# Order of the tensor engine's expert work around the last transposes of the third layer norm, with a semaphore declaration removed

A Trainium2 kernel in raw Bass, reviewed for correctness before it was run.

## The reference

~~~python
import numpy as np
import jax
import jax.numpy as jnp
def _softmax(x, axis=-1):
    return jax.nn.softmax(x, axis=axis)
def _gelu(x):
    return jax.nn.gelu(x, approximate=True)
def _silu(x):
    return jax.nn.silu(x)
def _sigmoid(x):
    return jax.nn.sigmoid(x)
def _layernorm(x, axis=-1, eps=1e-05):
    m = jnp.mean(x, axis=axis, keepdims=True)
    v = jnp.var(x, axis=axis, keepdims=True)
    return (x - m) / jnp.sqrt(v + eps)
def _scatter_add(tgt, idx, src, axis=0):
    return tgt.at[idx].add(src)
def _segment_sum(src, seg, n):
    return jax.ops.segment_sum(src, seg, n)
kernel_name = 'mk_perceiver_d1_seqx_r2_55089e'
def setup_inputs(seed: int=0):
    np.random.seed(seed)
    _w = jnp.asarray
    def _rec_inputs():
        import jax
        import jax.numpy as jnp
        _rk = jax.random.key(seed)
        x = 7.22e-05 + 1 * jax.random.normal(jax.random.fold_in(_rk, 1), (1, 512, 512), jnp.float32)
        _lenS = 512 - jax.random.randint(jax.random.fold_in(_rk, 7), (1,), 0, max(1, 512 // 4) + 1, jnp.int32)
        _lenS2 = 8192 - jax.random.randint(jax.random.fold_in(_rk, 8), (1,), 0, max(1, 8192 // 4) + 1, jnp.int32)
        _ctx_1024P = jax.random.normal(jax.random.fold_in(_rk, 11), (1, 16, 512), jnp.float32)
        _ctx_1024c = jax.random.dirichlet(jax.random.fold_in(_rk, 511), 0.3 * jnp.ones((16,), jnp.float32), (1, 8192))
        _ctx_1024t = jnp.einsum('bsk,bkd->bsd', _ctx_1024c, _ctx_1024P)
        _ctx_1024t = _ctx_1024t * jax.lax.rsqrt(jnp.mean(jnp.square(_ctx_1024t)) + 1e-12) * 0.953939
        ctx_1024 = 4.13588e-05 + 0.999923 * (_ctx_1024t + 0.3 * jax.random.normal(jax.random.fold_in(_rk, 611), (1, 8192, 512), jnp.float32))
        return (x, ctx_1024)
    x, ctx_1024 = _rec_inputs()
    def _L0_xattn_setup():
        import jax, jax.numpy as jnp
        import numpy as np
        D_MODEL = 512
        NHEAD = 16
        key = jax.random.key(seed)
        ks = jax.random.split(key, 11)
        B, S, D = (4, 1024, D_MODEL)
        scale = 1.0 / np.sqrt(D)
        inp = {'q': jax.random.normal(ks[0], (B, S, D), jnp.float32), 'k': jax.random.normal(ks[1], (B, S, D), jnp.float32), 'v': jax.random.normal(ks[2], (B, S, D), jnp.float32), 'Wq': jax.random.normal(ks[3], (D, D), jnp.float32) * scale, 'bq': jnp.zeros((D,), jnp.float32), 'Wk': jax.random.normal(ks[4], (D, D), jnp.float32) * scale, 'bk': jnp.zeros((D,), jnp.float32), 'Wv': jax.random.normal(ks[5], (D, D), jnp.float32) * scale, 'bv': jnp.zeros((D,), jnp.float32), 'Wo': jax.random.normal(ks[6], (D, D), jnp.float32) * scale, 'bo': jnp.zeros((D,), jnp.float32)}
        return inp
    _L0_xattn_all = _L0_xattn_setup()
    _L0_xattn_in = {k: v for k, v in _L0_xattn_all.items() if k in ('Wq', 'bq', 'Wk', 'bk', 'Wv', 'bv', 'Wo', 'bo')}
    del _L0_xattn_all
    def _L0_attn_setup():
        import jax, jax.numpy as jnp
        import numpy as np
        DIM = 512
        HEADS = 16
        DHEAD = DIM // HEADS
        EPS_NORM = 1e-06
        EPS_DEN = 1e-06
        def rmsnorm(x, w):
            xf = x.astype(jnp.float32)
            return (w * xf * jax.lax.rsqrt(jnp.mean(xf * xf, axis=-1, keepdims=True) + EPS_NORM)).astype(x.dtype)
        key = jax.random.key(seed)
        ks = jax.random.split(key, 6)
        b, n = (4, 2048)
        x = jax.random.normal(ks[0], (b, n, DIM), dtype=jnp.float32)
        W_qkv = jax.random.normal(ks[1], (DIM, 3 * DIM), dtype=jnp.float32) * DIM ** (-0.5)
        qn_w = jnp.ones((DIM,), dtype=jnp.float32)
        kn_w = jnp.ones((DIM,), dtype=jnp.float32)
        W_out = jax.random.normal(ks[2], (DIM, DIM), dtype=jnp.float32) * DIM ** (-0.5)
        b_out = jnp.zeros((DIM,), dtype=jnp.float32)
        return {'x': x, 'W_qkv': W_qkv, 'qn_w': qn_w, 'kn_w': kn_w, 'W_out': W_out, 'b_out': b_out}
    _L0_attn_all = _L0_attn_setup()
    _L0_attn_in = {k: v for k, v in _L0_attn_all.items() if k in ('W_qkv', 'qn_w', 'kn_w', 'W_out', 'b_out')}
    del _L0_attn_all
    def _L0_ffn_setup():
        import jax, jax.numpy as jnp
        import numpy as np
        from jax import lax
        H = 512
        E = 8
        E_MLP = E - 4
        TOP_K = 2
        I = 256
        KC = 4
        SHARED_SCALE = 1.0
        key = jax.random.key(seed)
        ks = jax.random.split(key, 8)
        B, S = (4, 2048)
        s_h = 1.0 / np.sqrt(H)
        s_i = 1.0 / np.sqrt(I)
        return {'hidden_states': jax.random.normal(ks[0], (B, S, H), dtype=jnp.float32), 'Wr': jax.random.normal(ks[1], (H, E), dtype=jnp.float32) * s_h, 'router_bias': jnp.zeros((E,), dtype=jnp.float32), 'Wg': jax.random.normal(ks[2], (E_MLP, H, I), dtype=jnp.float32) * s_h, 'Wu': jax.random.normal(ks[3], (E_MLP, H, I), dtype=jnp.float32) * s_h, 'Wd': jax.random.normal(ks[4], (E_MLP, I, H), dtype=jnp.float32) * s_i, 'conv_w': jax.random.normal(ks[5], (KC, 1, H), dtype=jnp.float32) * (1.0 / np.sqrt(KC)), 'conv_b': jnp.zeros((H,), dtype=jnp.float32)}
    _L0_ffn_all = _L0_ffn_setup()
    _L0_ffn_in = {k: v for k, v in _L0_ffn_all.items() if k in ('Wr', 'router_bias', 'Wg', 'Wu', 'Wd', 'conv_w', 'conv_b')}
    del _L0_ffn_all
    return {'x': x, 'ctx_1024': ctx_1024, 'L0_xattn_Wq': _L0_xattn_in['Wq'], 'L0_xattn_bq': _L0_xattn_in['bq'], 'L0_xattn_Wk': _L0_xattn_in['Wk'], 'L0_xattn_bk': _L0_xattn_in['bk'], 'L0_xattn_Wv': _L0_xattn_in['Wv'], 'L0_xattn_bv': _L0_xattn_in['bv'], 'L0_xattn_Wo': _L0_xattn_in['Wo'], 'L0_xattn_bo': _L0_xattn_in['bo'], 'L0_attn_W_qkv': _L0_attn_in['W_qkv'], 'L0_attn_qn_w': _L0_attn_in['qn_w'], 'L0_attn_kn_w': _L0_attn_in['kn_w'], 'L0_attn_W_out': _L0_attn_in['W_out'], 'L0_attn_b_out': _L0_attn_in['b_out'], 'L0_ffn_Wr': _L0_ffn_in['Wr'], 'L0_ffn_router_bias': _L0_ffn_in['router_bias'], 'L0_ffn_Wg': _L0_ffn_in['Wg'], 'L0_ffn_Wu': _L0_ffn_in['Wu'], 'L0_ffn_Wd': _L0_ffn_in['Wd'], 'L0_ffn_conv_w': _L0_ffn_in['conv_w'], 'L0_ffn_conv_b': _L0_ffn_in['conv_b']}
def reference(x, ctx_1024, L0_xattn_Wq, L0_xattn_bq, L0_xattn_Wk, L0_xattn_bk, L0_xattn_Wv, L0_xattn_bv, L0_xattn_Wo, L0_xattn_bo, L0_attn_W_qkv, L0_attn_qn_w, L0_attn_kn_w, L0_attn_W_out, L0_attn_b_out, L0_ffn_Wr, L0_ffn_router_bias, L0_ffn_Wg, L0_ffn_Wu, L0_ffn_Wd, L0_ffn_conv_w, L0_ffn_conv_b):
    import jax
    import jax.numpy as jnp
    def _L0_xattn_ref(q, k, v, Wq, bq, Wk, bk, Wv, bv, Wo, bo):
        import jax, jax.numpy as jnp
        import numpy as np
        D_MODEL = 512
        NHEAD = 16
        qp = jnp.einsum('bsd,ed->bse', q, Wq) + bq
        kp = jnp.einsum('bsd,ed->bse', k, Wk) + bk
        vp = jnp.einsum('bsd,ed->bse', v, Wv) + bv
        scale = 1.0 / np.sqrt(D_MODEL / NHEAD)
        scores = jnp.einsum('bqd,bkd->bqk', qp, kp) * scale
        attn = jax.nn.softmax(scores, axis=-1)
        out = jnp.einsum('bqk,bkd->bqd', attn, vp)
        return jnp.einsum('bsd,ed->bse', out, Wo) + bo
    def _L0_attn_ref(x, W_qkv, qn_w, kn_w, W_out, b_out):
        import jax, jax.numpy as jnp
        import numpy as np
        DIM = 512
        HEADS = 16
        DHEAD = DIM // HEADS
        EPS_NORM = 1e-06
        EPS_DEN = 1e-06
        def rmsnorm(x, w):
            xf = x.astype(jnp.float32)
            return (w * xf * jax.lax.rsqrt(jnp.mean(xf * xf, axis=-1, keepdims=True) + EPS_NORM)).astype(x.dtype)
        b, n, _ = x.shape
        qkv = x @ W_qkv
        q, k, v = jnp.split(qkv, 3, axis=-1)
        q = rmsnorm(q, qn_w)
        k = rmsnorm(k, kn_w)
        def split_heads(t):
            return t.reshape(b, n, HEADS, DHEAD).transpose(0, 2, 1, 3)
        q, k, v = map(split_heads, (q, k, v))
        q = jax.nn.relu(q).astype(jnp.float32)
        k = jax.nn.relu(k).astype(jnp.float32)
        v = v.astype(jnp.float32)
        kv = jnp.einsum('bhnd,bhne->bhde', k, v)
        out = jnp.einsum('bhnd,bhde->bhne', q, kv)
        k_sum = k.sum(axis=2)
        normalizer = jnp.einsum('bhnd,bhd->bhn', q, k_sum) + EPS_DEN
        out = out / normalizer[..., None]
        out = out.transpose(0, 2, 1, 3).reshape(b, n, DIM)
        return out @ W_out + b_out
    def _L0_ffn_ref(hidden_states, Wr, router_bias, Wg, Wu, Wd, conv_w, conv_b):
        import jax, jax.numpy as jnp
        import numpy as np
        from jax import lax
        H = 512
        E = 8
        E_MLP = E - 4
        TOP_K = 2
        I = 256
        KC = 4
        SHARED_SCALE = 1.0
        B, S, Hd = hidden_states.shape
        T = B * S
        x = hidden_states.reshape(T, Hd)
        scores = jax.nn.sigmoid(x @ Wr)
        _, idx = lax.top_k(scores + router_bias, TOP_K)
        w = jnp.take_along_axis(scores, idx, axis=-1)
        w = w / (jnp.sum(w, axis=-1, keepdims=True) + 1e-09)
        cw = jnp.zeros((T, E), dtype=x.dtype).at[jnp.arange(T)[:, None], idx].add(w)
        g = jnp.einsum('th,ehi->tei', x, Wg)
        u = jnp.einsum('th,ehi->tei', x, Wu)
        hid = jax.nn.silu(g) * u
        mlp_out = jnp.einsum('tei,eih->teh', hid, Wd)
        routed = jnp.einsum('te,teh->th', cw[:, :E_MLP], mlp_out)
        routed = routed + cw[:, E_MLP:E_MLP + 1] * x
        routed = routed + cw[:, E_MLP + 2:E_MLP + 3] * x
        routed = routed + cw[:, E_MLP + 3:E_MLP + 4] * jax.nn.relu(x)
        routed = routed.reshape(B, S, Hd)
        shared = lax.conv_general_dilated(hidden_states, conv_w, window_strides=(1,), padding=[(KC - 1, 0)], dimension_numbers=('NHC', 'HIO', 'NHC'), feature_group_count=Hd) + conv_b
        return routed + SHARED_SCALE * shared
    x = x + _L0_xattn_ref(_layernorm(x, axis=-1), ctx_1024, ctx_1024, L0_xattn_Wq, L0_xattn_bq, L0_xattn_Wk, L0_xattn_bk, L0_xattn_Wv, L0_xattn_bv, L0_xattn_Wo, L0_xattn_bo)
    x = x + _L0_attn_ref(_layernorm(x, axis=-1), L0_attn_W_qkv, L0_attn_qn_w, L0_attn_kn_w, L0_attn_W_out, L0_attn_b_out)
    x = x + _L0_ffn_ref(_layernorm(x, axis=-1), L0_ffn_Wr, L0_ffn_router_bias, L0_ffn_Wg, L0_ffn_Wu, L0_ffn_Wd, L0_ffn_conv_w, L0_ffn_conv_b)
    return x
_drawn_inputs = setup_inputs
def setup_inputs(seed=0):
    import zlib
    import numpy as np
    out = dict(_drawn_inputs(seed))
    spreads = {'L0_xattn_bq': (0.0, 0.1),
     'L0_xattn_bk': (0.0, 0.8),
     'L0_xattn_bv': (0.0, 0.1),
     'L0_xattn_bo': (0.0, 0.1),
     'L0_attn_qn_w': (1.0, 0.6),
     'L0_attn_kn_w': (1.0, 0.6),
     'L0_attn_b_out': (0.0, 0.1),
     'L0_ffn_router_bias': (0.0, 0.1),
     'L0_ffn_conv_b': (0.0, 0.1)}
    factors = {}
    for name, (base, spread) in spreads.items():
        noise = np.random.default_rng([zlib.crc32(name.encode()), seed]).standard_normal(out[name].shape)
        drawn = base * np.exp(spread * noise) if base else spread * noise
        out[name] = jnp.asarray(drawn.astype(out[name].dtype))
    for name, factor in factors.items():
        out[name] = (out[name] * factor).astype(out[name].dtype)
    return out
~~~

## The kernel before

This version passed the check below.

Parts that the change does not touch are left out, as marked.

~~~python
from contextlib import ExitStack
import concourse.bass as bass
from concourse import mybir
ALU = mybir.AluOpType
ACT = mybir.ActivationFunctionType
AX = mybir.AxisListType
F32 = mybir.dt.float32
F32R = mybir.dt.float32r
P = 128
D = 512
C = D // P
T = 512
TT = T // P
KEYS = 8192
KB = 512
NB = KEYS // KB
KC = KB // P
STEPS = NB * TT
GROUP = 2 * TT
GROUPS = STEPS // GROUP
HALF = T // 2
SCALE = float(D // 16) ** -0.5
LN_EPS = 1e-5
RMS_EPS = 1e-6
DEN_EPS = 1e-6
TOP_EPS = 1e-9
DH = 32
HG = P // DH
VW = P + HG
E = 8
EM = 4
HID = 256
IC = HID // P
M = EM * IC
TAPS = 4
WARM = 10
KEEP_WARM = 4
PAD = TAPS - 1
LOWEST = -3.0e38
ARENA = 184
PIECE = C * HID
PIECES = [("g", 0), ("u", 0), ("g", 1), ("u", 1), ("d", 0), ("g", 2), ("u", 2), ("d", 1), ("g", 3), ("u", 3),
          ("d", 2), ("d", 3)]
COLS = {}
NCOLS = 0
# ... lines 46 to 48 left out
ROWS = {"bo": (0, D), "kn": (D, 2 * D), "b_out": (2 * D, 3 * D), "rb": (3 * D, 3 * D + E)}
NROWS = 3 * D + E
def perceiver_block(nc, x, ctx_t, ctx_n, wq_t, wk_in, wv_t, wo_t, wqkv_in, wout_in, pieces, cols_in, rows_in, out):
    with ExitStack() as stack:
        def sb(name, shape, dt=F32, on=stack):
            return on.enter_context(nc.sbuf_tensor(name, shape, dt))
        def sem(name):
            return stack.enter_context(nc.semaphore(name))
        bank = stack.enter_context(nc.psum_tensor("bank", [P, 8, 512], F32))
# ... lines 58 to 62 left out
        stats = sb("stats", [P, TT, 6])
        mv = sb("mv", [P, TT, 2])
        var = sb("var", [P, TT])
        std = sb("std", [P, TT])
        rstd = sb("rstd", [P, TT])
        ones = sb("ones", [P, 1])
        shift = sb("shift", [P, TT])
        arena = sb("arena", [P, ARENA * 256])
        base = nc.sbuf_base - ARENA * 1024
        def col(name, i):
            a = COLS[name] + i
            return cols[:, a:a + 1]
        def row(name):
            a, b = ROWS[name]
            return rows[:, a:b]
        def at(kib, name, shape, dt=F32):
            size = 4
            for n in shape[1:]:
                size *= n
            assert kib * 1024 + size <= ARENA * 1024
            return nc.alloc_sbuf_tensor_at(name, shape, dt, offset=base + int(kib * 1024))
        def parts(kib, name, shape):
            size = 4
            for n in shape[1:]:
                size *= n
            return at(kib, name + "_h", shape, F32R), at(kib + size / 1024, name + "_l", shape, F32R)
        xT = parts(0, "xT", [P, C, T])
        wq = parts(16, "wq", [P, C, D])
        wk = parts(32, "wk", [P, C, D])
        wq_raw = at(144, "wq_raw", [P, C, D])
        wk_raw = at(152, "wk_raw", [P, C, D])
        qT = parts(112, "qT", [P, C, T])
        qb = at(164, "qb", [P, C, T])
        wv_raw = at(0, "wv_raw", [P, C, D])
        wo_raw = at(8, "wo_raw", [P, C, D])
        wv = parts(16, "wv", [P, C, D])
        wo = parts(32, "wo", [P, C, D])
        qk = parts(48, "qk", [P, C, T])
        raw_t = [at(64 + 8 * b, f"raw_t{b}", [P, C, KB]) for b in range(2)]
        raw_n = [at(80 + 8 * b, f"raw_n{b}", [P, KC, D]) for b in range(2)]
        ct = [parts(96 + 16 * b, f"ct{b}", [P, C, KB]) for b in range(2)]
        cn = [parts(128 + 16 * b, f"cn{b}", [P, KC, D]) for b in range(2)]
        probs = [at(160 + 2 * b, f"probs{b}", [P, KB]) for b in range(2)]
        pt = [parts(164 + 4 * b, f"pt{b}", [P, KC, P]) for b in range(2)]
        acc = xn
        small = at(175.5, "small", [P, 11 * TT])
        def stat(n, width=1):
            return small[:, n * TT:(n + width) * TT]
        run_max = stat(0, 2).rearrange("p (m t) -> p m t", m=2)
        block_max, neg_max, exp_bias, key_bias, alpha, row_sum, den, inv_den = (stat(n) for n in range(2, 10))
        kvmask = at(172.5, "kvmask", [P, VW])
        lower = at(173.25, "lower", [P, E, E])
        wr = parts(175.6875, "wr", [P, C, E])
        wqkv = [ct[0], cn[0], ct[1]]
        wout = cn[1]
        vT = parts(48, "vT", [P, C, T])
        square = at(48, "square", [P, D])
        qs = at(64, "qs", [P, TT, D])
        ks = at(72, "ks", [P, TT, D])
        vs = at(80, "vs", [P, TT, C, VW])
        qrT = at(160, "qrT", [P, C, T])
        kv = at(168.25, "kv", [P, C, VW])
        heads = qs
        late = at(62, "late", [P, 512])
        def late_stat(a, *dims):
            n = 1
            for d in dims:
                n *= d
            v = late[:, a:a + n]
            names = " ".join("abc"[:len(dims)])
            sizes = {"abc"[i]: dims[i] for i in range(len(dims))}
            return v.rearrange(f"p ({names}) -> p {names}", **sizes) if len(dims) > 1 else v
        ssq = late_stat(0, TT, 2)
        rms = late_stat(8, TT, 2)
        rrms = late_stat(16, TT, 2)
        norm = late_stat(32, TT, C, HG)
        rnorm = late_stat(96, TT, C, HG)
        sig = late_stat(160, TT, E)
        biased = late_stat(192, TT, E)
        rank = late_stat(224, TT, E)
        gate = late_stat(256, TT, E)
        cw = late_stat(288, TT, E)
        gsum = late_stat(320, TT)
        grec = late_stat(324, TT)
        cw_id = late_stat(328, TT)
        piece_raw = [at(176 + 4 * b, f"piece_raw{b}", [P, PIECE]) for b in range(2)]
        piece = [parts(k, f"piece{n}", [P, PIECE]) for n, k in enumerate((16, 24, 32, 40, 96, 104, 112, 120, 128, 136, 144, 152))]
        order = {(kind, e): n for n, (kind, e) in enumerate(PIECES)}
        xf = at(160, "xf", [P, C, PAD + T])
        score_rows = at(168.25, "score_rows", [E, T])
        above = at(170.25, "above", [P, TT, E, E])
        tied = at(171.25, "tied", [P, TT, E, E])
        conv = at(48, "conv", [P, C, T])
        relu_x = at(56, "relu_x", [P, 2, D])
        hid = [parts(64 + 4 * b, f"hid{b}", [P, T]) for b in range(3)]
        hid_full = [at(76 + 2 * b, f"hid_full{b}", [P, T]) for b in range(2)]
        act_g = [at(80 + 2 * b, f"act_g{b}", [P, T]) for b in range(2)]
        x_loaded = [sem(f"x_loaded{t}") for t in range(TT)]
        cols_loaded = sem("cols_loaded")
        rows_loaded = sem("rows_loaded")
        wq_loaded = [sem(f"wq_loaded{e}") for e in range(C)]
        wk_loaded = sem("wk_loaded")
        wv_loaded = sem("wv_loaded")
        wo_loaded = sem("wo_loaded")
        piece_loaded = [sem(f"piece_loaded{b}") for b in range(2)]
        piece_high = sem("piece_high")
        piece_ready = sem("piece_ready")
        wq_high = sem("wq_high")
        wq_ready = sem("wq_ready")
        wk_high = sem("wk_high")
        wk_ready = sem("wk_ready")
        wvo_high = sem("wvo_high")
        wvo_ready = sem("wvo_ready")
        raw_loaded = [sem(f"raw_loaded{b}") for b in range(2)]
        out_stored = sem("out_stored")
        ident_ready = sem("ident_ready")
        ones_ready = sem("ones_ready")
        pads_ready = sem("pads_ready")
        masks_ready = sem("masks_ready")
        bo_added = sem("bo_added")
        ln_step = sem("ln_step")
        var_ready = sem("var_ready")
        std_ready = sem("std_ready")
        shift_ready = sem("shift_ready")
        xn_ready = sem("xn_ready")
        xnT_psum = sem("xnT_psum")
        xh_ready = sem("xh_ready")
        xl_ready = sem("xl_ready")
        xf_ready = sem("xf_ready")
        q_psum = sem("q_psum")
        qTh_ready = sem("qTh_ready")
        qTl_ready = sem("qTl_ready")
        qb_step = sem("qb_step")
        acc_cleared = sem("acc_cleared")
        wr_high = sem("wr_high")
        wr_ready = sem("wr_ready")
        qk_psum = sem("qk_psum")
        qkh_ready = sem("qkh_ready")
        qkl_ready = sem("qkl_ready")
        keyb_psum = sem("keyb_psum")
        init_done = sem("init_done")
        ctxh_ready = sem("ctxh_ready")
        ctxl_ready = sem("ctxl_ready")
        s_done = sem("s_done")
        max_step = sem("max_step")
        bias_ready = sem("bias_ready")
        exp_done = sem("exp_done")
        alpha_ready = sem("alpha_ready")
        t_done = sem("t_done")
        pth_ready = sem("pth_ready")
        ptl_ready = sem("ptl_ready")
        pv_done = sem("pv_done")
        acc_done = sem("acc_done")
        den_done = sem("den_done")
        inv_ready = sem("inv_ready")
        v_psum = sem("v_psum")
        vTh_ready = sem("vTh_ready")
        vTl_ready = sem("vTl_ready")
        y_psum = sem("y_psum")
        x1_ready = sem("x1_ready")
        bout_added = sem("bout_added")
        q2_psum = sem("q2_psum")
        k2_psum = sem("k2_psum")
        v2_psum = sem("v2_psum")
        q_ssq = sem("q_ssq")
        k_ssq = sem("k_ssq")
        ms_ready = sem("ms_ready")
        rms_ready = sem("rms_ready")
        rrms_ready = sem("rrms_ready")
        qs_ready = sem("qs_ready")
        kw_ready = sem("kw_ready")
        k_ready = sem("k_ready")
        v_ready = sem("v_ready")
        qsT_psum = sem("qsT_psum")
        qrT_ready = sem("qrT_ready")
        kv_psum = sem("kv_psum")
        kv_ready = sem("kv_ready")
        la_psum = sem("la_psum")
        norm_ready = sem("norm_ready")
        rnorm_ready = sem("rnorm_ready")
        heads_ready = sem("heads_ready")
        z_psum = sem("z_psum")
        x2_ready = sem("x2_ready")
        route_psum = sem("route_psum")
        sig_ready = sem("sig_ready")
        route_step = sem("route_step")
        scoreT_psum = sem("scoreT_psum")
        cw_ready = sem("cw_ready")
        xs_added = sem("xs_added")
        relu_ready = sem("relu_ready")
        conv_step = sem("conv_step")
        conv_ready = sem("conv_ready")
        g_psum = sem("g_psum")
        u_psum = sem("u_psum")
        silu_ready = sem("silu_ready")
        hid_full_ready = sem("hid_full_ready")
        hidh_ready = sem("hidh_ready")
        hid_ready = sem("hid_ready")
        down_psum = sem("down_psum")
        conv_psum = sem("conv_psum")
        out_ready = sem("out_ready")
        def wait(eng, s, n):
            if isinstance(n, int) and n <= 0:
                return
            eng.wait_ge(s, n)
        def over_steps(eng, step):
            for i in range(GROUP):
                step(i, i)
            with eng.Fori(1, GROUPS - 1) as g:
                for u in range(GROUP):
                    step(g * GROUP + u, u)
            for u in range(GROUP):
                step(STEPS - GROUP + u, u, last=True)
        block = stack.enter_context(nc.Block())
        @block.sync
        def _(sp):
            for t in range(0, TT, 2):
                for n in range(t, t + 2):
                    sp.dma_start(xs[:, n, :], x[n]).then_inc(x_loaded[n], 16)
                for e in range(t, t + 2):
                    sp.dma_start(wq_raw[:, e, :], wq_t[e]).then_inc(wq_loaded[e], 16)
            sp.dma_start(cols[:], cols_in).then_inc(cols_loaded, 16)
            sp.dma_start(wk_raw[:], wk_in).then_inc(wk_loaded, 16)
            for b in range(2):
                sp.dma_start(raw_t[b][:], ctx_t[b]).then_inc(raw_loaded[b], 16)
                sp.dma_start(raw_n[b][:], ctx_n[b]).then_inc(raw_loaded[b], 16)
            sp.dma_start(rows[:], rows_in.partition_broadcast(P)).then_inc(rows_loaded, 16)
            sp.wait_ge(q_psum, 2 * C)
            sp.dma_start(wv_raw[:], wv_t).then_inc(wv_loaded, 16)
            sp.dma_start(wo_raw[:], wo_t).then_inc(wo_loaded, 16)
            for n in range(2):
                sp.dma_start(piece_raw[n][:], pieces[n]).then_inc(piece_loaded[n], 16)
            with sp.Fori(1, NB // 2) as g:
                for b in range(2):
                    sp.wait_ge(ctxl_ready, g * (2 * TT) + (b - 1) * TT)
                    sp.dma_start(raw_t[b][:], ctx_t[bass.ds(g * 2 + b, 1)].rearrange("a p c k -> (a p) c k")).then_inc(raw_loaded[b], 16)
                    sp.dma_start(raw_n[b][:], ctx_n[bass.ds(g * 2 + b, 1)].rearrange("a p c k -> (a p) c k")).then_inc(raw_loaded[b], 16)
            for b in range(2):
                sp.wait_ge(ctxl_ready, (NB - 1 + b) * TT)
                sp.dma_start(raw_t[b][:], wqkv_in[2 * b]).then_inc(raw_loaded[b], 16)
                sp.dma_start(raw_n[b][:], wqkv_in[1] if b == 0 else wout_in).then_inc(raw_loaded[b], 16)
            for n in range(2, len(PIECES)):
                sp.wait_ge(piece_ready, n - 1)
                sp.dma_start(piece_raw[n % 2][:], pieces[n]).then_inc(piece_loaded[n % 2], 16)
            for t in range(TT):
                sp.wait_ge(out_ready, t + 1)
                sp.dma_start(out[t], xs[:, t, :]).then_inc(out_stored, 16)
            sp.wait_ge(out_stored, 16 * TT)
        @block.gpsimd
        def _(pool):
            pool.memset(ident[:], 0.0).then_inc(ident_ready, 1)
            pool.wait_ge(ident_ready, 1)
            pool.affine_select(out=ident[:], in_=ident[:], compare_op=ALU.not_equal, fill=1.0, base=0,
                               pattern=[[-1, P]], channel_multiplier=1).then_inc(ident_ready, 1)
            for e in range(C):
                pool.wait_ge(wq_high, e + 1)
                pool.tensor_tensor(wq[1][:, e, :], wq_raw[:, e, :], wq[0][:, e, :].bitcast(F32), ALU.subtract).then_inc(wq_ready, 1)
            pool.wait_ge(wk_high, 1)
            pool.tensor_tensor(wk[1][:], wk_raw[:], wk[0][:].bitcast(F32), ALU.subtract).then_inc(wk_ready, 1)
            pool.memset(ones[:], 1.0).then_inc(ones_ready, 1)
            pool.wait_ge(cols_loaded, 16)
            a = COLS["wr"]
            pool.tensor_copy(wr[0][:].rearrange("p c e -> p (c e)"), cols[:, a:a + C * E]).then_inc(wr_high, 1)
            pool.wait_ge(wr_high, 1)
            pool.tensor_tensor(wr[1][:].rearrange("p c e -> p (c e)"), cols[:, a:a + C * E],
                               wr[0][:].rearrange("p c e -> p (c e)").bitcast(F32), ALU.subtract).then_inc(wr_ready, 1)
            pool.wait_ge(xnT_psum, TT)
            pool.memset(acc[:], 0.0).then_inc(acc_cleared, 1)
            pool.wait_ge(rows_loaded, 16)
            pool.wait_ge(xn_ready, TT)
            for t in range(TT):
                pool.tensor_tensor(xs[:, t, :], xs[:, t, :], row("bo"), ALU.add).then_inc(bo_added, 1)
            pool.wait_ge(qk_psum, 2 * C)
            for n, (raw, w, loaded) in enumerate(((wv_raw, wv, wv_loaded), (wo_raw, wo, wo_loaded))):
                pool.wait_ge(loaded, 16)
                pool.tensor_copy(w[0][:], raw[:]).then_inc(wvo_high, 1)
                pool.wait_ge(wvo_high, n + 1)
                pool.tensor_tensor(w[1][:], raw[:], w[0][:].bitcast(F32), ALU.subtract).then_inc(wvo_ready, 1)
            pool.memset(kvmask[:], 0.0).then_inc(masks_ready, 1)
            pool.memset(lower[:], 0.0).then_inc(masks_ready, 1)
            pool.wait_ge(masks_ready, 2)
            made = 2
            for h in range(HG):
                pool.memset(kvmask[h * DH:(h + 1) * DH, h * DH:(h + 1) * DH], 1.0).then_inc(masks_ready, 1)
                made += 1
                pool.wait_ge(masks_ready, made)
                pool.memset(kvmask[h * DH:(h + 1) * DH, P + h:P + h + 1], 1.0).then_inc(masks_ready, 1)
                made += 1
                pool.wait_ge(masks_ready, made)
            for e in range(1, E):
                pool.memset(lower[:, e, 0:e], 1.0).then_inc(masks_ready, 1)
                made += 1
                pool.wait_ge(masks_ready, made)
            pool.wait_ge(ctxl_ready, (NB + 2) * TT)
            pool.memset(vs[:, :, :, P:VW], 1.0).then_inc(pads_ready, 1)
            def split_piece(n):
                pool.wait_ge(piece_loaded[n % 2], 16 * (n // 2 + 1))
                pool.tensor_copy(piece[n][0][:], piece_raw[n % 2][:]).then_inc(piece_high, 1)
                pool.wait_ge(piece_high, n + 1)
                pool.tensor_tensor(piece[n][1][:], piece_raw[n % 2][:], piece[n][0][:].bitcast(F32),
                                   ALU.subtract).then_inc(piece_ready, 1)
            pool.wait_ge(y_psum, TT)
            for n in range(0, 4):
                split_piece(n)
            pool.wait_ge(xn_ready, 3 * TT)
            for t in range(TT):
                pool.tensor_tensor(xs[:, t, :], xs[:, t, :], row("b_out"), ALU.add).then_inc(bout_added, 1)
            pool.wait_ge(v2_psum, TT)
            for n in range(4, 8):
                split_piece(n)
            pool.wait_ge(la_psum, TT)
            pool.memset(xf[:, :, 0:PAD], 0.0).then_inc(pads_ready, 1)
            for n in range(8, 10):
                split_piece(n)
            pool.wait_ge(z_psum, TT)
            for n in range(10, 12):
                split_piece(n)
        def terms_with(e, t):
            return e * TT + t + 1 + 2 * min(TT, IC * (e + 1))
        XT_BANKS = (0, 1, 2, 3)
        Q_BANKS = ((4, 5, 6, 7), (0, 1, 2, 3))
        ON_BANKS = (6, 7, 0, 1)
        V_BANKS = ((2, 3, 4, 5), (6, 7, 0, 1))
        Y_BANKS = (2, 3, 4, 5)
        X1_BANKS = (6, 7, 0, 1)
        KQV_BANKS = (2, 3, 4, 5, 6, 7)
        QT_BANKS = (0, 1)
        KV_BANKS = (2, 3, 4, 5)
        LA_BANKS = (6, 0, 2, 4)
        HEAD_BANKS = (6, 7, 0, 1)
        X2_BANKS = (4, 5, 6, 7)
        MASKS = 2 + 2 * HG + E - 1
# ... lines 395 to 856 left out
        def _(pe):
# ... lines 858 to 879 left out
            def q_half(h, e):
                pe.wait_ge(xl_ready, 2 * (h + 1))
                pe.wait_ge(wq_ready, e + 1)
                part = slice(h * HALF, (h + 1) * HALF)
                project(Q_BANKS[h][e], [cut(wq, e, c * P, (c + 1) * P) for c in range(C)],
                        [cut(xT, c, part.start, part.stop) for c in range(C)], cols=part).then_inc(q_psum, 1)
            transpose_x(0)
            warm(KEEP_WARM)
# ... lines 888 to 898 left out
            for h in range(2):
                pe.wait_ge(qTl_ready, (h + 1) * C)
                part = slice(h * HALF, (h + 1) * HALF)
                for c in range(C):
                    project(Q_BANKS[h][c], [cut(wk, e, c * P, (c + 1) * P) for e in range(C)],
                            [cut(qT, e, part.start, part.stop) for e in range(C)], cols=part).then_inc(qk_psum, 1)
            def scores(i, u):
                t, b, m = u % TT, u % 2, (u // TT) % 2
# ... lines 907 to 919 left out
                    ins.then_inc(keyb_psum, 1)
            def transposes(i, u):
                b = u % 2
                pe.wait_ge(exp_done, i + 1)
                wait(pe, ptl_ready, i - 1)
                for c in range(KC):
                    ins = pe.transpose(bank[:, 2 + b, c * P:(c + 1) * P], probs[b][:, c * P:(c + 1) * P], ident[:])
                ins.then_inc(t_done, 1)
            def weighted_sums(i, u):
                t, b, m = u % TT, u % 2, (u // TT) % 2
                pe.wait_ge(ptl_ready, i + 1)
                if t == 0:
                    pe.wait_ge(ctxl_ready, i + 4)
                wait(pe, acc_done, i - 1)
                ins = project(4 + b, [cut(pt[b], c, 0, P) for c in range(KC)],
                              [cut(cn[m], c, 0, D) for c in range(KC)])
                ins.then_inc(pv_done, 1)
            def step(i, u, last=False):
                if not (isinstance(i, int) and i >= STEPS):
                    scores(i, u)
                if not (isinstance(i, int) and (i < 1 or i > STEPS)):
                    transposes(i - 1, (u - 1) % GROUP)
                if not (isinstance(i, int) and i < 2):
                    weighted_sums(i - 2, (u - 2) % GROUP)
            over_steps(pe, step)
            def transpose_output(t):
                pe.wait_ge(xn_ready, TT + t + 1)
                transpose_tile(acc, t, ON_BANKS[t]).then_inc(xnT_psum, 1)
            def v_half(h, e):
                pe.wait_ge(xl_ready, TT + 2 * (h + 1))
                part = slice(h * HALF, (h + 1) * HALF)
                project(V_BANKS[h][e], [cut(wv, c, e * P, (e + 1) * P) for c in range(C)],
                        [cut(xT, c, part.start, part.stop) for c in range(C)], cols=part).then_inc(v_psum, 1)
            transposes(STEPS - 1, GROUP - 1)
            transpose_output(0)
            weighted_sums(STEPS - 2, GROUP - 2)
            transpose_output(1)
            weighted_sums(STEPS - 1, GROUP - 1)
            transpose_output(2)
            pe.wait_ge(ptl_ready, STEPS)
            v_half(0, 0)
            v_half(0, 1)
            transpose_output(3)
            pe.wait_ge(acc_done, STEPS)
            v_half(0, 2)
            v_half(0, 3)
            for e in range(C):
                v_half(1, e)
            def transpose_x1(t):
                pe.wait_ge(xn_ready, 2 * TT + t + 1)
                transpose_tile(xn, t, X1_BANKS[t]).then_inc(xnT_psum, 1)
            for t in range(TT):
                pe.wait_ge(vTl_ready, (t // 2 + 1) * C)
                if t == TT - 1:
                    transpose_x1(0)
                project(Y_BANKS[t], [cut(vT, e, t * P, (t + 1) * P) for e in range(C)],
                        [cut(wo, e, 0, D) for e in range(C)]).then_inc(y_psum, 1)
            transpose_x1(1)
            def transpose_q(t):
                pe.wait_ge(qs_ready, t + 1)
                wait(pe, qrT_ready, t - 1)
                for c in range(C):
                    ins = pe.transpose(bank[:, QT_BANKS[t % 2], c * P:(c + 1) * P], qs[:, t, c * P:(c + 1) * P], ident[:])
                ins.then_inc(qsT_psum, 1)
            pe.wait_ge(ctxl_ready, (NB + 2) * TT)
            for t in range(TT):
                pe.wait_ge(xl_ready, 2 * TT + t + 1)
                for s, (w, done) in enumerate(((wqkv[1], k2_psum), (wqkv[0], q2_psum), (wqkv[2], v2_psum))):
                    n = 3 * t + s
                    if n < 4:
                        pe.wait_ge(x1_ready, n + 1)
                    elif n < 6:
                        pe.wait_ge(xl_ready, 2 * TT + n - 3)
                    if n >= 6:
                        pe.wait_ge((kw_ready, qs_ready, v_ready)[s], t - 1)
                    project(KQV_BANKS[n % 6], [cut(xT, c, t * P, (t + 1) * P) for c in range(C)],
                            [cut(w, c, 0, D) for c in range(C)]).then_inc(done, 1)
                if t < 2:
                    transpose_x1(t + 2)
                if t >= 1:
                    if t == 1:
                        pe.wait_ge(xl_ready, 3 * TT - 1)
                    if t == 2:
                        pe.wait_ge(xl_ready, 3 * TT)
                    transpose_q(t - 1)
            transpose_q(TT - 1)
            pe.wait_ge(kw_ready, TT)
            pe.wait_ge(v_ready, TT)
            pe.wait_ge(k_ready, TT)
            pe.wait_ge(pads_ready, 1)
            for c in range(C):
                for t in range(TT):
                    ins = pe.matmul(bank[:, KV_BANKS[c], 0:VW], ks[:, t, c * P:(c + 1) * P], vs[:, t, c, :],
                                    start=(t == 0), stop=(t == TT - 1))
                ins.then_inc(kv_psum, 1)
            def linear(t):
                pe.wait_ge(qrT_ready, TT)
                for c in range(C):
                    if t == 0:
                        pe.wait_ge(kv_ready, c + 1)
                    ins = pe.matmul(bank[:, LA_BANKS[t] + c // 2, c % 2 * VW:(c % 2 + 1) * VW],
                                    qrT[:, c, t * P:(t + 1) * P], kv[:, c, :], start=True, stop=True)
                ins.then_inc(la_psum, 1)
            for t in range(TT - 1):
                linear(t)
            def transpose_heads(t):
                pe.wait_ge(heads_ready, t + 1)
                transpose_tile(heads, t, HEAD_BANKS[t]).then_inc(xnT_psum, 1)
            def transpose_x2(t):
                pe.wait_ge(xn_ready, 3 * TT + t + 1)
                transpose_tile(xn, t, X2_BANKS[t]).then_inc(xnT_psum, 1)
            transpose_heads(0)
            linear(TT - 1)
            transpose_heads(1)
            for t in range(TT):
                pe.wait_ge(xl_ready, 3 * TT + t + 1)
                if t == TT - 1:
                    transpose_x2(0)
                    transpose_x2(1)
                project(HEAD_BANKS[t], [cut(xT, c, t * P, (t + 1) * P) for c in range(C)],
                        [cut(wout, c, 0, D) for c in range(C)]).then_inc(z_psum, 1)
                if t < 2:
                    transpose_heads(t + 2)
            def route():
                pe.wait_ge(xf_ready, 1)
                pe.wait_ge(xl_ready, 5 * TT)
                pe.wait_ge(wr_ready, 1)
                project(4, [cut(wr, c, 0, E) for c in range(C)], [cut(xT, c, 0, T) for c in range(C)],
                        rows=slice(0, E)).then_inc(route_psum, 1)
            def expert(kind, e, chunks):
                return [w[:].rearrange("p (c n) -> p c n", c=chunks) for w in piece[order[kind, e]]]
            def gates(m, part=slice(0, T)):
                e, i = m // IC, m % IC
                pe.wait_ge(xl_ready, 4 * TT + part.stop // P)
                pe.wait_ge(piece_ready, order["g", e] + 1)
                wait(pe, silu_ready, m - 1)
                ins = project(m % 2, [cut(expert("g", e, C), c, i * P, (i + 1) * P) for c in range(C)],
                              [cut(xT, c, part.start, part.stop) for c in range(C)], cols=part)
                if part.stop == T:
                    ins.then_inc(g_psum, 1)
            def values(m, part=slice(0, T)):
                e, i = m // IC, m % IC
                pe.wait_ge(piece_ready, order["u", e] + 1)
                wait(pe, hid_full_ready, m - 1)
                ins = project(2 + m % 2, [cut(expert("u", e, C), c, i * P, (i + 1) * P) for c in range(C)],
                              [cut(xT, c, part.start, part.stop) for c in range(C)], cols=part)
                if part.stop == T:
                    ins.then_inc(u_psum, 1)
            def down(m):
                e, i = m // IC, m % IC
                pe.wait_ge(piece_ready, order["d", e] + 1)
                pe.wait_ge(hid_ready, m + 1)
                if m == 0:
                    pe.wait_ge(xf_ready, TT)
                    pe.wait_ge(route_step, 2)
                for t in range(TT):
                    if e > 0 and i == 0:
                        pe.wait_ge(xs_added, terms_with(e - 1, t))
                    project(4 + t, [tuple(h[:, t * P:(t + 1) * P] for h in hid[m % 3])],
                                  [cut(expert("d", e, IC), i, 0, D)], starts=(i == 0),
                            stops=(i == IC - 1)).then_inc(down_psum, 1)
            first, second = slice(0, HALF), slice(HALF, T)
            transpose_x2(2)
            gates(0, first)
            values(0, first)
            transpose_x2(3)
            for m, part in ((1, first), (0, second), (1, second)):
                gates(m, part)
                values(m, part)
            route()
            for m in range(2, M):
                gates(m)
                if m == 2:
                    pe.wait_ge(sig_ready, 1)
                    pe.wait_ge(xf_ready, 2)
                    for t in range(TT):
                        ins = pe.transpose(bank[:, 5, t * E:(t + 1) * E], score_rows[:, t * P:(t + 1) * P], ident[0:E, 0:E])
                    ins.then_inc(scoreT_psum, 1)
                values(m)
                down(m - 2)
            pe.wait_ge(conv_ready, C)
            pe.wait_ge(silu_ready, M)
            pe.wait_ge(hid_full_ready, M)
            for t in range(TT):
                for c in range(C):
                    ins = pe.transpose(bank[:, t, c * P:(c + 1) * P], conv[:, c, t * P:(t + 1) * P], ident[:])
                ins.then_inc(conv_psum, 1)
            down(M - 2)
            down(M - 1)
def kernel(x, ctx_1024, L0_xattn_Wq, L0_xattn_bq, L0_xattn_Wk, L0_xattn_bk, L0_xattn_Wv, L0_xattn_bv, L0_xattn_Wo,
           L0_xattn_bo, L0_attn_W_qkv, L0_attn_qn_w, L0_attn_kn_w, L0_attn_W_out, L0_attn_b_out, L0_ffn_Wr,
           L0_ffn_router_bias, L0_ffn_Wg, L0_ffn_Wu, L0_ffn_Wd, L0_ffn_conv_w, L0_ffn_conv_b):
    import numpy as np
    import concourse.bacc as bacc
    from concourse.bass_utils import run_bass_kernel_spmd
    def on_partitions(w):
        w = np.asarray(w)
        return np.ascontiguousarray(w.reshape(-1, P, w.shape[-1]).transpose(1, 0, 2))
    def column(v):
        return np.asarray(v).reshape(-1, P).T
    ctx = np.asarray(ctx_1024)[0].reshape(NB, KC, P, C, P)
    wqkv = np.asarray(L0_attn_W_qkv)
    matrices = {"g": L0_ffn_Wg, "u": L0_ffn_Wu, "d": L0_ffn_Wd}
    arrays = {
        "x": np.ascontiguousarray(np.asarray(x)[0].reshape(TT, P, D)),
        "ctx_t": np.ascontiguousarray(ctx.transpose(0, 4, 3, 1, 2).reshape(NB, P, C, KB)),
        "ctx_n": np.ascontiguousarray(ctx.transpose(0, 2, 1, 3, 4).reshape(NB, P, KC, D)),
        "wq_t": np.ascontiguousarray(np.asarray(L0_xattn_Wq).reshape(C, P, C, P).transpose(0, 3, 2, 1).reshape(C, P, D)),
        "wk_in": on_partitions(L0_xattn_Wk),
        "wv_t": on_partitions(np.asarray(L0_xattn_Wv).T),
        "wo_t": on_partitions(np.asarray(L0_xattn_Wo).T),
        "wqkv_in": np.stack([on_partitions(wqkv[:, s * D:(s + 1) * D]) for s in range(3)]),
        "wout_in": on_partitions(L0_attn_W_out),
        "pieces": np.stack([on_partitions(np.asarray(matrices[kind])[e]).reshape(P, PIECE) for kind, e in PIECES]),
        "cols_in": np.ascontiguousarray(np.concatenate(
            [column(L0_xattn_bq), column(L0_xattn_bk), column(L0_xattn_bv), column(L0_attn_qn_w),
             column(L0_ffn_conv_b),
             np.asarray(L0_ffn_conv_w).reshape(TAPS, C, P).transpose(2, 1, 0).reshape(P, C * TAPS),
             on_partitions(L0_ffn_Wr).reshape(P, C * E)], axis=1)),
        "rows_in": np.concatenate([np.asarray(v).reshape(-1) for v in
                                   (L0_xattn_bo, L0_attn_kn_w, L0_attn_b_out, L0_ffn_router_bias)]),
    }
    nc = bacc.Bacc("TRN2", target_bir_lowering=False, num_devices=1)
    args = {name: nc.dram_tensor(name, a.shape, mybir.dt.from_np(a.dtype), kind="ExternalInput").ap()
            for name, a in arrays.items()}
    out = nc.dram_tensor("out", (TT, P, D), F32, kind="ExternalOutput").ap()
    perceiver_block(nc, **args, out=out)
    result = run_bass_kernel_spmd(nc, [arrays], core_ids=[0])
    return result.results[0]["out"].reshape(1, T, D)
~~~

## The change

The change gives the tensor engine more work on the first half of the tokens while the last tile's residual add and layer norm are still running. The first-half gate projection of hidden chunk 1 now runs before `transpose_x2(3)`, and the matching value projection follows the transpose. The second-half projections of chunks 0 and 1 become a short loop in the same order as before. The declaration of `k_ssq` is dropped as unused.

~~~diff
--- before.py
+++ after.py
@@ -224,9 +224,8 @@
         q2_psum = sem("q2_psum")
         k2_psum = sem("k2_psum")
         v2_psum = sem("v2_psum")
         q_ssq = sem("q_ssq")
-        k_ssq = sem("k_ssq")
         ms_ready = sem("ms_ready")
         rms_ready = sem("rms_ready")
         rrms_ready = sem("rrms_ready")
         qs_ready = sem("qs_ready")
@@ -1081,12 +1080,14 @@
             first, second = slice(0, HALF), slice(HALF, T)
             transpose_x2(2)
             gates(0, first)
             values(0, first)
+            gates(1, first)
             transpose_x2(3)
-            for m, part in ((1, first), (0, second), (1, second)):
-                gates(m, part)
-                values(m, part)
+            values(1, first)
+            for m in range(2):
+                gates(m, second)
+                values(m, second)
             route()
             for m in range(2, M):
                 gates(m)
                 if m == 2:
~~~

## The check

The check is the build for the chip, then a run in the instruction-level simulator with its race detector on. The run must end, and the outputs must be finite and agree with the reference within bounds. The ways it can end:

A. it passes
B. a data race: two accesses to the same memory (SBUF, PSUM or DRAM) that nothing orders, a PSUM bank conflict among them
C. a semaphore race: a wait that different increments can meet, or an increment or clear that is not ordered with a wait and can change what the wait sees
D. deadlock or hang: instructions wait on each other for ever, whether the build finds the cycle, the simulator stops, or the run times out
E. NaN or inf turns up in an output or on the way
F. wrong values: finite, but they differ from the reference by more than the check allows
G. a read of memory that was never written or still holds another tile's data, or an access out of bounds
H. the build refuses the kernel: no space, an operand or instruction that the hardware rules do not allow, or a check of the builder such as low-precision accumulation
I. the chip stops the program with an error

## The review, before the run

The arithmetic is unchanged. Effectively one call moves: `gates(1, first)` now runs before `transpose_x2(3)` instead of after it. The question is what that transpose's wait was protecting.

**Bank 1, the doubtful place.** `gates(m)` writes bank `m % 2`, so `gates(1, first)` writes columns 0 to 255 of bank 1. The previous user of bank 1 is the attention output projection of tile 3, since `HEAD_BANKS = (6, 7, 0, 1)` and `project(HEAD_BANKS[t], ...)` runs with t = 3. Its result must be added to `xs[:, 3, :]` by a reader on another engine, in the part not shown.

In the old order, `transpose_x2(3)` waited `xn_ready >= 3 * TT + 4 = 16`. Tile 3's normalized values need the residual sum, which needs the read of bank 1. That wait therefore proved bank 1 free before `gates(1, first)`.

In the new order the waits before that write are:
- `transpose_x2(2)`: `xn_ready >= 15`, which covers x2 tiles 0 to 2.
- `gates`: `xl_ready >= 4 * 4 + 256 // 128 = 18`, the low parts of x2 tiles 0 and 1.
- `piece_ready >= 1`, and `>= 2` from `values(0, first)`. These come from Pool and say nothing about bank 1.
- `wait(pe, silu_ready, m - 1)` with m = 1, which is `n <= 0` and emits nothing.

None of these depends by data on tile 3's add. No `x2_ready` wait appears in the shown tensor code. By contrast, the x1 phase guards its reused banks directly with `pe.wait_ge(x1_ready, n + 1)`.

Order can survive only by accident of the hidden instruction order. It holds if the engine that reads bank 1 does so before signalling `xl_ready` 18, or before the shift that feeds `xn_ready` 15. The tensor order argues against this. Transposes of x2 tiles 0 and 1 are issued before the twelve-matmul projection of tile 3, so their splits can finish while that projection runs. Moving the gate forward also pays only if tile 1's split is early and tile 3's norm is late.

In time, the read probably finishes during `transpose_x2(2)`, `gates(0, first)` and `values(0, first)`. That is timing, not order. The PSUM page of the Trainium skill says a matmul write and another engine's read of one bank and quadrant must be kept apart by a semaphore.

**Other banks, safe.**
- Bank 0 (`gates(0, first)`) held tile 2's projection, and `xn_ready >= 15` still covers its read.
- Banks 2 and 3 (`values`) were last read for the tile 2 linear output, closed by the `heads_ready` waits.
- Bank 7 (`transpose_x2(3)`) held tile 1's projection, closed by `xn_ready >= 14`.

**Accumulation groups, safe.** The halves use disjoint columns, and each projection closes before the next one in its bank starts. The flag clear for a second half leaves the first half's finished data intact.

**Operands, safe.** `gates(1, first)` reads `xT` columns 0 to 255, covered by 18, and piece ("g", 0), covered by `piece_ready >= 1`. `transpose_x2(3)` does not touch `xT` itself.

**Counts, safe.** `g_psum` and `u_psum` increment only when `part.stop == T`, still once per m and in the order 0, 1. `xnT_psum` still gets tile 3's increment after tile 2's.

**Deadlock, unlikely.** Tile 3's norm needs `z_psum` 4, issued well before, and no result of `gates(1, first)`. `gates(0, second)` waits `xl_ready >= 20`, after `transpose_x2(3)`.

**`k_ssq`.** No shown line uses it. A leftover use in the omitted part would be a name error at build, but the edit looks like the removal of a dead semaphore.

**Numerics.** Same products and same order within each sum.

The least trust goes to `gates(1, first)` standing ahead of `transpose_x2(3)`, for the read of bank 1.

A 0.35, B 0.58, C 0.01, D 0.01, E 0.005, F 0.015, G 0.005, H 0.02, I 0.005

Forecast: B

## The result

The version failed with a data race.

~~~text
PsumBankConflict: PSUM bank conflict (core 0): PE WRITE(bank) and the earlier DVE READ(bank) both use PSUM bank 1, partitions 0-31, and nothing orders them: the earlier instruction is DVE instruction #690 and engine PE is only synchronized with DVE instructions through #689. Two engines may not access one 2048-byte PSUM bank within the same 32-partition quadrant at the same time, reads included and whether or not their bytes overlap (here partitions 0-127 on DVE and 0-127 on PE): the bank is one single-ported RAM per partition and the hardware does not arbitrate. On trn2 the NEFF runs to completion and NRT reports TRAINIUM_NC_ERROR_TYPE_PSUM_COLLISION (NRT_EXEC_COMPLETED_WITH_ERR, code 1004), a colliding read can return corrupted data and a colliding Activation or DVE write is mostly dropped; measured for every pairing of a PE write, an Activation read or write and a DVE read or write in one block, clean across quadrants and across banks. Order the two with a semaphore wait, or put them on different banks. (neuron-cc's scheduler fences such pairs, in a pass concourse does not run; Tile serializes the accesses to each PSUM bank.)
Prior Instruction I-1713 : DVE TensorTensor wait:S[bout_added]>=4 out=[dt.float32@xs_set+1536:[[2048, 128], [1, 512]]] in=[dt.float32@xs_set+1536:[[2048, 128], [1, 512]], dt.float32@bank_set+512:[[4096, 128], [1, 512]]] op=AluOpType.add  update:S[x2_ready]++1
Current Instruction I-3544 :  PE Matmult wait:S[piece_ready]>=1 out=[dt.float32@bank_set+512:[[4096, 128], [1, 256]]] in=[dt.float32r@xT_h_49_set:[[2048, 128], [1, 256]], dt.float32r@piece0_h_102_set+128:[[1024, 128], [1, 128]]] start_tensor_calc=True stop_tensor_calc=False tile_size=(128, 128) tile_position=(0, 0) 
~~~

## The repair

A later version passed the same check. Against the failing version:

~~~diff
--- before.py
+++ after.py
@@ -1075,18 +1075,19 @@
                     if e > 0 and i == 0:
                         pe.wait_ge(xs_added, terms_with(e - 1, t))
                     project(4 + t, [tuple(h[:, t * P:(t + 1) * P] for h in hid[m % 3])],
                                   [cut(expert("d", e, IC), i, 0, D)], starts=(i == 0),
                             stops=(i == IC - 1)).then_inc(down_psum, 1)
             first, second = slice(0, HALF), slice(HALF, T)
             transpose_x2(2)
             gates(0, first)
             values(0, first)
+            pe.wait_ge(x2_ready, TT)
             gates(1, first)
             transpose_x2(3)
             values(1, first)
             for m in range(2):
                 gates(m, second)
                 values(m, second)
             route()
             for m in range(2, M):
                 gates(m)
~~~

## Why

The reported write is the first matmul of `gates(1, first)`. Its output `bank_set+512:[[4096, 128], [1, 256]]` is columns 0 to 255 of bank 1. Its operands are 256 columns of `xT_h` and 128 columns of `piece0_h` starting at 128. Piece 0 is ("g", 0), and `i * P` is 128 for i = 1, so m = 1.

The earlier access is the residual add of tile 3. It writes `xs_set+1536`, and 1536 / 512 = 3. It reads bank 1, where `HEAD_BANKS[3]` = 1 put the attention output projection. It runs on DVE and updates `x2_ready`.

Before the change, `transpose_x2(3)` stood between the two. It runs `pe.wait_ge(xn_ready, 3 * TT + t + 1)`, which for t = 3 is 16. The normalized values of tile 3 depend on the sum that this add writes, so the wait also meant that bank 1 had been read. That wait does not name bank 1; the order came as a side effect of a wait for other data.

The change put `gates(1, first)` ahead of that wait. What remains before the write:

- `transpose_x2(2)` waits `xn_ready` 15, which is tile 2.
- `gates` waits `xl_ready` 4 * 4 + 2 = 18, which is x2 tiles 0 and 1.
- `piece_ready` is waited at 1, and at 2 in `values(0, first)`; Pool increments it.
- `wait(pe, silu_ready, m - 1)` has n = 0 and emits nothing.

None of these waits for tile 3's add. The tool agrees: PE is "only synchronized with DVE instructions through #689", and the add is #690. The order stops one DVE instruction short. Which instruction #689 is, and which wait brings PE up to it, is not settled, because the DVE program is among the lines left out.

The repair is one line, `pe.wait_ge(x2_ready, TT)`, before `gates(1, first)`. The message shows that the add carries the update of `x2_ready` itself, so the increment is tied to the instruction that reads the bank. With one increment per tile, the value 4 cannot be reached before tile 3's add is done. The per-tile count is read from the name, `TT` and the one update shown; the other adds are left out. PE issues in program order, so the matmul follows the wait. This is a cure: it creates the missing order between the reader and the next writer, and it does not hide the access. The add needs the last `z_psum` projection, which stands earlier in PE's code, and nothing from `gates(1, first)`, so the wait closes no cycle. The repaired version passed.

The rest of the change has no part in the fault. Removing `k_ssq` let the kernel build and run as far as this conflict. The second-half calls keep their old order in the new loop. `values(1, first)` still follows `transpose_x2(3)`, and the repair leaves it there.

The repaired order still allows the gate to start before tile 3's normalization is complete. Whether that saves time is not shown.

## On a chip

It could do harm on a chip: the PSUM page of the Trainium skill says hardware does not arbitrate a PE write against a VectorE read of one bank and quadrant, raises `PSUM_COLLISION` with status 1004, and mostly returns wrong data to the reader, here the residual add of tile 3. By the code, a matmul that got wholly ahead would also replace columns 0 to 255 of the projection with gate values before the add. Whether the two would meet in time on a given run is not shown.

## The review in hindsight

The review was right in both cause and letter. The deciding step was to ask what the moved call had been waiting behind: "That wait therefore proved bank 1 free before `gates(1, first)`." It then listed each wait left in the new order and found "None of these depends by data on tile 3's add."

It also turned `m % 2` and `HEAD_BANKS` into the same physical bank and named tile 3's residual add as the reader. The message confirms bank 1, the add and the 256-column write.

The review left one escape open, that the reading engine's own order might place the add before a signal PE already waits on. The tool closed that: PE's knowledge of DVE ends at #689, and the add is #690. The review also saw that a read which probably finishes in time is not an ordered read. Nothing shown contradicts a step of it.

## What to carry to other kernels

When a call moves ahead of another in one engine's stream, list the waits inside the call it passed and ask which buffers those waits were also protecting. A wait for normalized data can be the only thing that frees a PSUM bank, although it never names the bank. For each moved matmul, work out the physical bank, find the last read or write of it by each other engine, and check that a wait orders the matmul after it, such as a wait on the semaphore which that access itself increments. Disjoint columns or a likely gap in time do not replace that wait, since the rule holds per bank and 32-partition quadrant.
